# A change to a kernel

A Trainium2 kernel in raw Bass. Each change is traced through the code before it is run; then its result is given, and at the end why.

## The kernel

This version passes the check below. Parts that the changes do not touch are left out, as marked.

~~~python
from contextlib import ExitStack
import numpy as np
import concourse.bass as bass
from concourse import mybir
ALU = mybir.AluOpType
ACT = mybir.ActivationFunctionType
AX = mybir.AxisListType
F32 = mybir.dt.float32
BF16 = mybir.dt.bfloat16
F16 = mybir.dt.float16
I32 = mybir.dt.int32
I16 = mybir.dt.int16
U32 = mybir.dt.uint32
P = 128
EPS = 1e-5
FAR = 1.0e6
FP4_MAX, FP8_MAX, BLOCK = 6.0, 448.0, 16
FP8_TINY = 2.0 ** -9
FP8_NORM = 2.0 ** -6
FINE = 2.0 ** -14
GRID = 1.5 * 2.0 ** 32
# ... lines 22 to 24 left out
class Steps:
    def __init__(self, eng, sem):
        self.eng, self.sem, self.n, self.i, self.per, self.start = eng, sem, 0, None, 0, 0
    def enter(self, i, per):
        self.i, self.per, self.start = i, per, self.n
    def leave(self, times):
        assert self.n - self.start == self.per, (self.n - self.start, self.per)
        self.n = self.start + self.per * times
        self.i = None
    def put(self, ins):
        ins.then_inc(self.sem, 1)
        self.n += 1
        return self.n
    def need(self, n=None):
        n = self.n if n is None else n
        self.eng.wait_ge(self.sem, n if self.i is None else self.i * self.per + n)
    def link(self, ins):
        self.put(ins)
        self.need()
def two_layers_kernel(nc, x, itok, ctxT, ctxO, mask, w_redT, wgT, W1, b1, W2, b2,
                      WqT, bq, WkT, bk, WvT, bv, bvc, WoT, bo, gate_w, up_w, down_w, s_in, s_in_down, out):
    NT, D = x.shape
    NB, S = ctxT.shape[1], ctxT.shape[3]
    DC = D // P
# ... lines 49 to 62 left out
    C_LG, C_MR, C_ID = D, D + E2, D + E2 + 2
    R2 = NT + P
    NSL = -(-((NT + E2 * (P - 1)) // P) // 8) * 8
# ... lines 66 to 72 stand in the diff
    FF = gate_w.shape[1] * P
    FT = FF // P
    KW = 64
# ... lines 76 to 81 left out
    with es:
        def sb(name, shape, dt=F32, stack=es):
            return stack.enter_context(nc.sbuf_tensor(name, shape, dt))
# ... lines 85 to 88 left out
        bank = [es.enter_context(nc.psum_tensor(f"bank{i}", [P, 512], F32)) for i in range(2)]
# ... lines 90 to 93 left out
        identb = sb("identb", [P, P], BF16)
        ones = sb("ones", [P, P])
        before = sb("before", [P, P])
# ... lines 97 to 205 left out
        ec = ExitStack()
        X2 = sb("X2", [P, NXT, D], F32, ec)
        st2 = sb("st2", [P, NXT, 6], F32, ec)
        mv2 = sb("mv2", [P, NXT, 2], F32, ec)
        sd2 = sb("sd2", [P, NXT], F32, ec)
        rs2 = sb("rs2", [P, NXT], F32, ec)
        nm2 = sb("nm2", [P, NXT], F32, ec)
        gmx = sb("gmx", [P, 12], F32, ec)
        wraw = sb("wraw", [P, 3, FT * D], F32, ec)
        gT = sb("gT", [P, DC, FF], BF16, ec)
# ... lines 216 to 221 stand in the diff
        ctxo = sb("ctxo", [P, D], F32, ec2)
        ctxoT = sb("ctxoT", [P, DC, P], F32, ec2)
        fo = sb("fo", [P, D], F32, ec2)
# ... lines 225 to 228 left out
        V = sb("V", [P, 2, NH * VW], F32, eg)
# ... lines 230 to 240 left out
        nS = [sb(f"nS{h}", [P, NH, KW], F32, en) for h in range(2)]
        nM = [sb(f"nM{h}", [P, NH], F32, en) for h in range(2)]
# ... lines 243 to 245 left out
        ec2.close()
        NQ = 2 * FF
        hh = [sb(f"hh{h}", [P, NQ], F32, ec) for h in range(2)]
# ... lines 249 to 256 stand in the diff
        xqT = sb("xqT", [P, 4, DC, P], BF16, ec)
        hqT = sb("hqT", [P, 2, FT, P], BF16, ec)
        yo = sb("yo", [P, 2, 2, D], F32, ec)
        ec.close()
# ... lines 261 to 263 left out
        NBX, NBH = 4 * D // BLOCK, 2 * NQ // BLOCK
# ... lines 265 to 271 left out
        def top(a):
            return a.bitcast(BF16).rearrange("p (n t) -> p n t", t=2)[:, :, 1]
# ... lines 274 to 302 left out
        n_kc, n_va, n_bo, n_subv = s_cke, s_cve, s_wo, s_sub
        n_S, n_add, n_max, n_sub, n_exp, n_pT, n_pTe, n_pv = [sem(n) for n in ("n_S", "n_add", "n_max", "n_sub", "n_exp", "n_pT", "n_pTe", "n_pv")]
        n_cn, n_cT, n_cTe, n_wo, n_fin = [sem(n) for n in ("n_cn", "n_cT", "n_cTe", "n_wo", "n_fin")]
        s_wl, s_wmx, s_war, s_wq, s_wT, s_wTe = [sem(n) for n in ("s_wl", "s_wmx", "s_war", "s_wq", "s_wT", "s_wTe")]
# ... lines 307 to 309 left out
        s_h, s_gs, s_nm2, s_x4 = sem("s_h"), sem("s_gs"), sem("s_nm2"), sem("s_x4")
# ... lines 311 to 317 left out
        def _(sp):
            def load_expert(e):
                sp.dma_start(W1s[:, bass.ds(e, 1)], W1[:, bass.ds(e, 1)]).then_inc(s_w, 16)
                sp.dma_start(W2s[:, bass.ds(e, 1)], W2[:, bass.ds(e, 1)]).then_inc(s_w, 16)
# ... lines 322 to 332 left out
            sp.dma_start(b1s[:], b1.rearrange("e h -> (e h)").partition_broadcast(P).rearrange("p (e h) -> p e h", e=E2)).then_inc(s_w, 16)
            sp.dma_start(b2s[:], b2.rearrange("e h -> (e h)").partition_broadcast(P).rearrange("p (e h) -> p e h", e=E2)).then_inc(s_w, 16)
# ... lines 335 to 349 left out
            for e in range(0, E2, 2):
                r = sp.value_load(zi[0:1, e:e + 1], min_val=0, max_val=E2 * R2)
                sp.dma_start(rows_d[bass.ds(r, P), :], zeros[:]).then_inc(s_zd, 16)
# ... lines 353 to 357 left out
            def load_group(g, h):
                for u in range(4):
                    r = sp.value_load(b_row[0:1, bass.ds(g * 4 + u, 1)], min_val=0, max_val=E2 * R2)
                    sp.dma_start(row[h][:, u, :], rows_d[bass.ds(r, P), :]).then_inc(s_ld[h], 16)
# ... lines 362 to 375 left out
            sp.dma_start(gmx[:, 6:7], s_in.partition_broadcast(P)).then_inc(s_wl, 16)
            sp.dma_start(gmx[:, 7:8], s_in_down.partition_broadcast(P)).then_inc(s_wl, 16)
            for n, w in enumerate((gate_w, up_w, down_w)):
                sp.dma_start(wraw[:, n, :], w.rearrange("p t d -> p (t d)")).then_inc(s_wl, 16)
# ... lines 380 to 387 left out
        def _(pool):
# ... lines 389 to 421 left out
            def gather(g):
                pool.sem_inc(s_idle, 1)
                for u in range(count1(g)):
                    pool.indirect_dma_start(xg[g % NXG][:, u, :], None, x,
                                            bass.IndirectOffsetOnAxis(ap=idxu[:, 4 * g + u:4 * g + u + 1], axis=0)).then_inc(s_gath[g % NXG], 16)
            def scatter(g):
                pool.wait_ge(s_pos, g + 1)
                pool.sem_inc(s_idle, 1)
# ... lines 430 to 443 left out
            with pool.Fori(0, NG2 // 2) as i:
                for h in range(2):
                    for u in range(4):
                        pool.wait_ge(s_x2, i * 8 + (h * 4 + u + 1))
                        pool.sem_inc(s_idle, 1)
# ... lines 449 to 453 left out
                pool.wait_ge(s_sc2[h], 64 * (NG2 // 2))
            pool.memset(mv2[:], 0.0)
            pool.memset(X2[:, 0:1, :], 0.0)
# ... lines 457 to 462 stand in the diff
                    st.link(pool.memset(nVB[h][0:KW, :, VW - 1], 1.0))
                    st.link(pool.memset(nVB[h][KW:2 * KW, :, 2 * VW - 1], 1.0))
                    pool.sem_inc(s_kbz, 1)
                def context(b):
                    pool.tensor_copy(nCB[:], ctxs[:, bass.ds(b, 2), :, S - KW:S].rearrange("p b c s -> p c b s")).then_inc(n_cb, 1)
                def subtract(b, q):
                    pool.wait_ge(n_max, b * 2 + (q + 1))
                    pool.sem_inc(s_idle, 1)
                    for m in range(POOLED):
                        ins = pool.tensor_scalar(nS[q][:, m, :], nS[q][:, m, :], nM[q][:, m:m + 1], None, ALU.subtract)
                    ins.then_inc(n_sub, 1)
                def batch(b, p=None):
                    subtract(b, 0)
                    if p is not None:
                        pool.wait_ge(n_kv, p)
                        context(b + 3)
                    subtract(b, 1)
                context(0)
# ... lines 481 to 489 stand in the diff
                pool.sem_inc(s_cv, 1)
                with pool.Fori(0, NB) as b:
# ... lines 492 to 499 stand in the diff
            act.wait_ge(s_const, N_CONST)
            act.activation(tscr[:], epsc[:], ACT.Sqrt)
            act.wait_ge(s_pe0, 2)
            act.activation(rnorm[:, 0, :], bank[7][:, 0:E2], ACT.Sqrt).then_inc(s_sq0, 1)
            act.wait_ge(s_gw, 1)
            for c in range(DC):
                ins = act.copy(ctxs[:, 0:NB, c, S:S + E2], gwp[:, c, 0:E2].unsqueeze(1).broadcast_to([P, NB, E2]))
            ins.then_inc(s_gwc, 1)
            for b in range(2):
                act.wait_ge(s_ge1, b + 1)
                act.copy(gexT[:, b, :], bank[4 + b]).then_inc(s_get, 1)
# ... lines 511 to 541 left out
            for e in range(1, E2, 2):
                r = act.value_load(zi[0:1, e:e + 1], min_val=0, max_val=E2 * R2)
                act.dma_start(rows_d[bass.ds(r, P), :], zeros[:]).then_inc(s_zd, 16)
            act.activation(tscr[:], tscr[:], ACT.Gelu)
            def scores_rows(g, h):
                act.wait_ge(s_dl, g + 1)
                act.activation(th[:], dl[:], ACT.Tanh, scale=0.5).then_inc(s_th, 1)
                for p in range(2):
                    act.wait_ge(s_tb, g * 2 + (p + 1))
                    act.copy(xt[h][:, 2 * p:2 * p + 2].rearrange("p u c t -> p (u c t)"), bank[p][:]).then_inc(s_xtb, 1)
            scores_rows(0, 0)
            with act.Fori(0, NG2 // 2) as i:
                for h in range(2):
# ... lines 555 to 558 left out
                    def hidden_out(u):
                        act.wait_ge(s_ht, g * 4 + (u + 1))
                        act.copy(hidT[:, u % 2].rearrange("p c t -> p (c t)"), bank[4 + u % 2][:]).then_inc(s_hte, 1)
# ... lines 562 to 572 left out
            act.wait_ge(s_cst, 1)
            act.activation(sd2[:, 0:5], mv2[:, 0:5, 1], ACT.Sqrt, bias=epsc[:, 0:1]).then_inc(s_csd, 1)
            def other_rows():
# ... lines 576 to 581 stand in the diff
            act.wait_ge(s_flag, 1)
            narrow = act.value_load(flag[0:1, 0:1], min_val=0, max_val=1)
            with act.If(narrow == 1):
                def rows_norm(bt):
                    act.wait_ge(n_ct, bt)
                    for q in range(2):
                        t = bt * 2 + (q + 1)
                        act.activation(xn3[:, q, :], X2[:, bass.ds(t, 1), :].rearrange("p o d -> p (o d)"), ACT.Identity,
                                       bias=nm2[:, bass.ds(t, 1)], scale=rs2[:, bass.ds(t, 1)]).then_inc(n_xn, 1)
                def rows_out(bt):
                    act.wait_ge(n_ct, bt + 1)
                    act.copy(xt3[:].rearrange("p c s -> p (c s)"), bank[6][:]).then_inc(n_xt, 1)
# ... lines 594 to 599 left out
                def values_out(b, q):
                    act.wait_ge(n_cT, b * 2 + (q + 1))
                    act.copy(ctxoT[:].rearrange("p c q -> p (c q)"), bank[0][:, 0:DC * P]).then_inc(n_cTe, 1)
                def exps(b, q):
                    for k in (1, 0):
                        act.wait_ge((n_sub, n_subv)[k], b * 2 + (q + 1))
# ... lines 606 to 608 left out
                def probs_out(b, q):
                    act.wait_ge(n_pT, b * 2 + (q + 1))
                    act.copy(nPT[q][:], turned).then_inc(n_pTe, 1)
# ... lines 612 to 618 left out
                def context_out(b, h, first=False):
                    if not first:
                        act.wait_ge(n_pv, b * 2 - 2)
                    V4 = bank[1][KW * h:KW * h + KW, D:2 * D].rearrange("p (n t w) -> p n t w", t=2, w=HD)
                    for t in range(2):
                        ins = act.copy(nVB[h][KW * t:KW * t + KW, :, VW * t:VW * t + HD], V4[:, :, t, :])
                    ins.then_inc(n_va, 1)
                def batch(b, h, first=False, second=False, p=None, last=False, end=False):
# ... lines 627 to 632 stand in the diff
                            rows_norm(b + 2)
                    if not end:
# ... lines 635 to 644 stand in the diff
                        keys_out(p)
                    if not end:
                        exps(b, 1)
# ... lines 648 to 671 left out
            with act.Else():
                other_rows()
                with act.Fori(0, NB) as b:
                    act.wait_ge(s_ct, b + 1)
                    act.copy(xt3[:].rearrange("p c s -> p (c s)"), bank[0][:]).then_inc(s_cxt, 1)
# ... lines 677 to 680 left out
                    for j in range(2 * NC4):
# ... lines 682 to 684 left out
                        for k in range(2):
                            ins = act.copy(pt[:, 4 * k:4 * k + 4, :].rearrange("p k q -> p (k q)"), bank[5 + k][:])
                        ins.then_inc(s_pTe, 1)
                        if j % NC4 == NC4 - 1:
# ... lines 689 to 694 stand in the diff
            act.activation(tscr[:], tscr[:], ACT.Silu)
            def rows_norm(g):
                for u in range(4):
                    t = g * 4 + (u + 1)
                    ins = act.activation(x4[:, u, :], X2[:, bass.ds(t, 1), :].rearrange("p o d -> p (o d)"), ACT.Identity,
                                         bias=nm2[:, bass.ds(t, 1)], scale=rs2[:, bass.ds(t, 1)])
                ins.then_inc(s_x4, 1)
                act.wait_ge(s_x4, g + 1)
                act.activation(absx, top(x4[:].rearrange("p u d -> p (u d)")), ACT.Abs).then_inc(s_ax, 1)
            def rows_half(g):
                act.wait_ge(s_vx, g + 1)
# ... lines 706 to 717 stand in the diff
            def silu(t, u, first=False):
                for k in range(2):
# ... lines 720 to 722 left out
                    act.activation(sil[:, u % 2, k * 512:(k + 1) * 512], bank[2 + k][:], ACT.Silu,
                                   scale=gmx[:, 8:9]).then_inc(s_sil, 1)
# ... lines 725 to 728 left out
            def hidden_half(g, p):
                act.wait_ge(s_vh, g * 2 + (p + 1))
                act.mul(hf[p][:], top(wraw[:, p, :]), ABOVE).then_inc(s_fh, 1)
            act.wait_ge(s_gs, 1)
# ... lines 733 to 735 left out
            for u in range(4):
                silu(u, u, first=u < 2)
# ... lines 738 to 747 stand in the diff
            def group(i, first=False, last=False):
                t = i * 4 + 4
# ... lines 750 to 780 left out
        def _(pe):
# ... lines 782 to 917 left out
            pe.transpose(bank[6][0:8, 0:P], bound[:], ident[:]).then_inc(s_bndT, 1)
            pe.wait_ge(s_bnd, 2)
# ... lines 920 to 925 stand in the diff
                    if not first:
                        pe.wait_ge(n_qe, bt)
# ... lines 928 to 931 left out
                def keys_values(p, first=False):
                    pe.wait_ge(n_cb, p + 1)
                    if not first:
                        pe.wait_ge(n_va, p * 2)
# ... lines 936 to 965 left out
                def probs_in(b, q, last=False):
                    pe.wait_ge(n_exp, b * 2 + (q + 1))
                    pe.wait_ge(n_add, b * 2 + (q + 1 if last else q + 2))
# ... lines 969 to 973 left out
                def weigh(b, h, q, first=False):
                    pe.wait_ge(n_pTe, b * 2 + (q + 1))
                    if q == 0:
                        pe.wait_ge(n_va, b + 1)
# ... lines 978 to 997 left out
                    ins.then_inc(n_wo, 1)
                def batch(b, h, first=False, p=None, last=False, end=False):
# ... lines 1000 to 1013 stand in the diff
                        project_turn(b - 1, 1)
                    if not last and not end and b is not NB - 2:
# ... lines 1016 to 1023 stand in the diff
                        weigh(b, h, 0, first=first)
                keys_values(0, first=True)
                rows_in(0, first=True)
                queries(0)
                for c in range(DC):
                    ins = pe.matmul(bank[7][:, 0:D], bvcS[:, c:c + 1].broadcast_to([P, P]), WoS[:, c, :], start=c == 0, stop=c == DC - 1)
# ... lines 1030 to 1041 left out
            with pe.Else():
                with pe.Fori(0, NB) as b:
# ... lines 1044 to 1079 left out
                    for j in range(2 * NC4):
# ... lines 1081 to 1099 left out
                        if c == NC4 - 1:
# ... lines 1101 to 1103 left out
                            ins.then_inc(s_cT, 1)
                            pe.wait_ge(s_cTe, b * 2 + (q + 1))
                            for k in range(DC):
# ... lines 1107 to 1124 stand in the diff
                    for c in range(DC):
                        ins = pe.transpose(bank[0][:].bitcast(BF16)[:, (u * DC + c) * P:(u * DC + c + 1) * P],
                                           xq[:, u, c * P:(c + 1) * P], identb[:])
# ... lines 1128 to 1136 left out
            def up(t, u, first=False):
                for k in range(2):
                    if not first:
                        pe.wait_ge(s_h, 2 * t + (k - 1))
                    for c in range(DC):
                        ins = pe.matmul(bank[4 + k][:], xqT[:, u, c, :], uT[:, c, k * 512:(k + 1) * 512],
                                        start=c == 0, stop=c == DC - 1)
                    ins.then_inc(s_um, 1)
            x_in(0)
            pe.wait_ge(s_xqe, 1)
# ... lines 1147 to 1159 stand in the diff
                    ins = pe.transpose(bank[(6, 0, 6, 6)[u]][:].bitcast(BF16)[:, c * P:(c + 1) * P],
                                       hq[u // 2][:, ((u % 2) * FT + c) * P:((u % 2) * FT + c + 1) * P], identb[:])
                ins.then_inc(s_hT, 1)
# ... lines 1163 to 1199 left out
        def _(v):
            st = Steps(v, s_v)
            tt, ts, red = v.tensor_tensor, v.tensor_scalar, v.tensor_reduce
            def bc(ap, n):
                return ap.unsqueeze(2).broadcast_to([ap.shape[0], ap.shape[1], n])
# ... lines 1205 to 1213 left out
            tt(ohs[:], bm(iota_c[:, 0:E1], 2), bc(itf[:], E1), ALU.is_equal).then_inc(s_dv0, 1)
# ... lines 1215 to 1218 left out
            ts(wredT_s[:], wredT_s[:], wmean[:, 1:2], None, ALU.subtract).then_inc(s_cen, 1)
# ... lines 1220 to 1273 left out
            def stats1(g):
# ... lines 1275 to 1278 left out
                v.sem_inc(s_idle, 1)
# ... lines 1280 to 1292 left out
            def row_stats(g):
# ... lines 1294 to 1298 left out
                v.sem_inc(s_idle, 1)
# ... lines 1300 to 1305 left out
            def choice(g):
# ... lines 1307 to 1310 left out
                v.sem_inc(s_idle, 1)
# ... lines 1312 to 1314 left out
                v.sem_inc(s_idle, 1)
# ... lines 1316 to 1320 left out
                tt(ohb[:, 0:m], oh[:, 0:m], bc(valid[:, 4 * g:4 * g + m], E2), ALU.mult).then_inc(s_oh, 1)
# ... lines 1322 to 1382 left out
            def next_rows(g, h, idx):
# ... lines 1384 to 1386 left out
                tt(dl[:], R[:, :, C_LG:C_LG + E2], bc(lmx[:], E2), ALU.subtract).then_inc(s_dl, 1)
                for u in range(4):
                    ts(xn0[:, u, :], R[:, u, 0:D], R[:, u, C_MR:C_MR + 1], R[:, u, C_MR + 1:C_MR + 2],
                       ALU.subtract, ALU.mult).then_inc(s_xb, 1)
            def next_scores(g, h):
# ... lines 1392 to 1402 left out
                v.sem_inc(s_idle, 1)
# ... lines 1404 to 1440 left out
            red(bound[:, 2:3], boundc[:], AX.X, ALU.max).then_inc(s_bnd, 1)
            v.drain().then_inc(s_bdone, 1)
            v.wait_ge(s_bndT, 1)
            red(boundm[:], bank[6][0:8, 0:P], AX.X, ALU.max).then_inc(s_bnd, 1)
# ... lines 1445 to 1457 left out
            def all_rows(done):
                v.sem_inc(s_idle, 1)
                for t in range(1, NTILE + 1):
                    ins = v.bn_aggr(mv2[:, t, :], st2[:, t, :])
                ins.then_inc(done, 1)
            v.wait_ge(s_bdone, 3)
            v.wait_ge(s_kbz, 1)
            def some_stats(k, steps):
                v.wait_ge(s_cx[k], 16)
                v.sem_inc(s_idle, 1)
# ... lines 1468 to 1470 left out
                v.sem_inc(s_idle, 1)
# ... lines 1472 to 1474 left out
            def inverse_rows(part, steps):
                v.wait_ge(s_csd, part + 1)
                r = (slice(0, 5), slice(5, NXT))[part]
                steps.link(v.reciprocal(rs2[:, r], sd2[:, r]))
                v.scalar_tensor_tensor(nm2[:, r], mv2[:, r, 0], -1.0, rs2[:, r], ALU.mult, ALU.mult).then_inc(s_nm2, 1)
            some_stats(0, st)
            def normed(out_, t):
                src = X2[:, bass.ds(t + 1, 1), :].rearrange("p o d -> p (o d)")
                if len(out_.shape) == 3:
                    src = src.rearrange("p (b k) -> p b k", k=BLOCK)
# ... lines 1485 to 1495 stand in the diff
                def keys_in(p, b, h):
                    v.wait_ge(n_kc, p + 1)
                    tt(nKB[h][:].rearrange("p c (t s) -> p c t s", t=2), nK[:, :, h, :].unsqueeze(2).broadcast_to([P, DC, 2, KW]),
                       own2[:].unsqueeze(1).unsqueeze(3).broadcast_to([P, DC, 2, KW]), ALU.mult).then_inc(n_kb, 1)
                def masked(b, q):
# ... lines 1501 to 1512 stand in the diff
                    stn.link(v.reciprocal(rsum[:], O3[:, :, HD]))
                    tt(nC[q][:].rearrange("p (h w) -> p h w", w=HD), O3[:, :, 0:HD], bc(rsum[:], HD),
                       ALU.mult).then_inc(n_cn, 1)
                def add_rows(b, q):
                    v.wait_ge(n_wo, b * 2 + (q + 1))
                    stn.link(tt(fo[:], bank[0][:, D:2 * D], boS[:], ALU.add))
                    xr = X2[:, bass.ds(b * 2 + (q + 1), 1), :].rearrange("p o d -> p (o d)")
                    tt(xr, fo[:], xr, ALU.add).then_inc(n_fin, 1)
                def new_stats(b, q):
                    v.wait_ge(n_fin, b * 2 + (q + 2))
                    return v.bn_stats(st2[:, bass.ds(b * 2 + (q + 1), 1), :].rearrange("p o w -> p (o w)"),
                                      X2[:, bass.ds(b * 2 + (q + 1), 1), :].rearrange("p o d -> p (o d)"))
# ... lines 1525 to 1531 left out
                masked(0, 0)
                shift(0, 0)
                for k in range(3, 6):
                    some_stats(k, stn)
                keys_in(0, 1, 1)
                masked(0, 1)
                shift(0, 1)
# ... lines 1539 to 1570 stand in the diff
                    divide(b, q)
                    add_rows(b, q)
                    ins = new_stats(b, q)
                stn.link(ins)
                all_rows(s_dst)
            with v.Else():
                stg = Steps(v, s_vg)
# ... lines 1578 to 1581 left out
                with v.Fori(0, NB) as b:
# ... lines 1583 to 1585 left out
                    for n in range(DC):
                        v.wait_ge(s_ck, b * DC + (n + 1))
                        v.scalar_tensor_tensor(KB[:, n, :].rearrange("p (h s) -> p h s", h=HG), bm(bank[1 + n][:, 0:S], HG),
                                               bkS[:, n:n + 1], bc(ownh[:], S), ALU.add, ALU.mult).then_inc(s_cke, 1)
# ... lines 1590 to 1593 left out
                    for j in range(2 * NC4):
# ... lines 1595 to 1604 left out
                        tt(sm[:, j % 2], sm[:, j % 2], bc(nm[:, j % 2, :], S), ALU.subtract).then_inc(s_sub, 1)
                        if c == NC4 - 1:
                            v.wait_ge(s_pv, b * 8 + (j + 1))
                            O3 = bank[7][:, 0:NH * VW].rearrange("p (h w) -> p h w", w=VW)
                            stg.link(v.reciprocal(rsum[:], O3[:, :, HD]))
                            tt(ctxo[:].rearrange("p (h w) -> p h w", w=HD), O3[:, :, 0:HD], bc(rsum[:], HD), ALU.mult).then_inc(s_cn, 1)
                            v.wait_ge(s_wo, b * 2 + (q + 1))
                            stg.link(tt(fo[:], bank[1][:, 0:D], boS[:], ALU.add))
# ... lines 1613 to 1619 stand in the diff
                stg.link(ins)
                all_rows(s_dst)
            v.drain().then_inc(s_cdone, 1)
            v.wait_ge(s_cdone, 4)
            v.wait_ge(s_dsd, 1)
# ... lines 1625 to 1700 stand in the diff
                n = BLOCK // 2
                a = a.rearrange("p (t k b) -> p t k b", t=t, k=BLOCK)
# ... lines 1703 to 1731 left out
            def hidden_scaled(p):
                tt(blocks(wraw[:, p, :], 2), blocks(hh[p][:], 2), each_block(inv4[:, pair_c[p]], 2), ALU.mult).then_inc(s_vh, 1)
# ... lines 1734 to 1743 left out
            def hidden_quantised(p):
                tt(blocks(hq[p][:], 2), blocks(hf[p][:], 2), each_block(scb[:, pair_c[p]], 2), ALU.mult).then_inc(s_hq, 1)
            def product(t, u):
                for k in range(2):
                    v.wait_ge(s_sil, 2 * t + (k + 1))
                    v.wait_ge(s_um, 2 * t + (k + 1))
                    o = (u % 2) * FF + k * 512
                    v.scalar_tensor_tensor(hh[u // 2][:, o:o + 512], bank[4 + k][:], gmx[:, 11:12],
                                           sil[:, u % 2, k * 512:(k + 1) * 512], ALU.mult, ALU.mult).then_inc(s_h, 1)
            def results(g, ks=(0, 1)):
                for k in ks:
                    v.wait_ge(s_dn, g * 4 + (2 * k + 2))
                    v.wait_ge(s_out[k], g * 16 + 16)
                    v.scalar_tensor_tensor(yo[:, k], bank[(1, 7)[k]][:].rearrange("p (t d) -> p t d", t=2), gmx[:, 10:11],
                                           X2[:, bass.ds(g * 4 + (2 * k + 1), 2), :], ALU.mult, ALU.add).then_inc(s_y, 2)
            def group(g, later):
# ... lines 1760 to 1780 left out
                product(t + 2, 2)
                hidden_quantised(1)
                product(t + 3, 3)
                if later:
                    results(g - 1, (1,))
            rows_sizes(0)
# ... lines 1787 to 1796 stand in the diff
                group(i + 1, True)
                st.leave(NTILE // 4 - 2)
# ... lines 1799 to 1810 left out
def kernel(x, itok_S_0_31, ctx_1024, mask_1x1xSxS2_fk1, L0_ffn_w_red, L0_ffn_wg, L0_ffn_W1, L0_ffn_b1, L0_ffn_W2,
# ... lines 1812 to 1817 left out
    B, S, D = x.shape
    NH, HD = 16, D // 16
    FF = L1_ffn_gate_w.shape[0]
# ... lines 1821 to 1829 left out
    def part(a, axis):
# ... lines 1831 to 1865 left out
    args = [nc.dram_tensor(f"in_{k}", a.shape, mybir.dt.from_np(a.dtype), kind="ExternalInput").ap()
            for k, a in arrays.items()]
    args.append(nc.dram_tensor("out", (B * S, D), F32, kind="ExternalOutput").ap())
# ... lines 1869 to 1873 left out
~~~

## The check

Each version is built for the chip and then run in the instruction-level simulator with its race detector on. The run must end, and the outputs must be finite and agree with the reference within bounds. A version can fail by a data race, a semaphore race, a deadlock, NaN or inf, wrong values, a read of memory that it has not written, or a refusal by the build. The simulator fills memory that was never written with NaN and refuses most reads of bytes that still belong to an earlier tile.

## Change 1, to the kernel above

~~~diff
--- before.py
+++ after.py
@@ -66,7 +66,8 @@
     NG2 = NSL // 4
     NSX = NSL + 8
     NH = 16
-    POOLED = 9
+    POOLED = 7
+    SLOTS = 8
     HD = D // NH
     VW = HD + 1
     NC4 = NH // 4
@@ -216,6 +217,13 @@
         uT = sb("uT", [P, DC, FF], BF16, ec)
         dT = sb("dT", [P, FT, D], BF16, ec)
         ec2 = ExitStack()
+        NWB = 3 * FT * D // BLOCK
+        wq = sb("wq", [P, 3 * FT * D], BF16, ec2)
+        wblk = sb("wblk", [P, 6, NWB], F32, ec2)
+        wblkb = sb("wblkb", [P, NWB], BF16, ec2)
+        wt = sb("wt", [P, 3 * FT * D // SLOTS], F32, ec2)
+        wb1 = sb("wb1", [P, 3 * FT * D // SLOTS], F16, ec2)
+        wb2 = sb("wb2", [P, 3 * FT * D // SLOTS], F16, ec2)
         xn3 = sb("xn3", [P, 2, D], F32, ec2)
         xt3 = sb("xt3", [P, DC, S], F32, ec2)
         rsum = sb("rsum", [P, NH], F32, ec2)
@@ -249,8 +257,6 @@
         qb1 = sb("qb1", [P, NQ], F16, ec)
         qb2 = sb("qb2", [P, NQ], F16, ec)
         hq = [sb(f"hq{h}", [P, NQ], BF16, ec) for h in range(2)]
-        blk = sb("blk", [P, 6, 3 * NQ // BLOCK], F32, ec)
-        blkb = sb("blkb", [P, 3 * NQ // BLOCK], BF16, ec)
         sil = sb("sil", [P, 2, FF], F32, ec)
         x4 = sb("x4", [P, 4, D], F32, ec)
         xq = sb("xq", [P, 4, D], BF16, ec)
@@ -457,6 +463,9 @@
             pool.memset(X2[:, NTILE + 1:NXT, :], 0.0).then_inc(s_kbz, 1)
             pool.wait_ge(s_flag, 1)
             narrow = pool.value_load(flag[0:1, 0:1], min_val=0, max_val=1)
+            def weight_maxima():
+                pool.wait_ge(s_wmx, 1)
+                pool.partition_all_reduce(gmx[:, 3:6], gmx[:, 0:3], P, bass.bass_isa.ReduceOp.max).then_inc(s_war, 1)
             with pool.If(narrow == 1):
                 for h in range(2):
                     st.link(pool.memset(nVB[h][:], 0.0))
@@ -481,9 +490,14 @@
                 pool.wait_ge(n_kv, 1)
                 context(2)
                 batch(0)
-                with pool.Fori(0, NB // 2 - 2) as i:
-                    batch(i * 2 + 1, p=i + 2)
-                    batch(i * 2 + 2)
+                batch(1, p=2)
+                pool.wait_ge(n_sub, 4)
+                pool.sem_inc(n_sub, 1)
+                pool.sem_inc(n_sub, 1)
+                weight_maxima()
+                with pool.Fori(0, NB // 2 - 3) as i:
+                    batch(i * 2 + 3, p=i + 3)
+                    batch(i * 2 + 4)
                 for b in range(NB - 3, NB):
                     batch(b)
             with pool.Else():
@@ -492,8 +506,7 @@
                     pool.wait_ge(s_cv, b + 1)
                     pool.tensor_copy(cb[:], ctxs[:, bass.ds(b, 1), :, 0:S].rearrange("p o c s -> p (o c) s")).then_inc(s_cb, 1)
                 pool.wait_ge(s_cv, NB + 1)
-            pool.wait_ge(s_wmx, 1)
-            pool.partition_all_reduce(gmx[:, 3:6], gmx[:, 0:3], P, bass.bass_isa.ReduceOp.max).then_inc(s_war, 1)
+                weight_maxima()
             pool.drain().then_inc(s_cdone, 1)
         @block.scalar
         def _(act):
@@ -576,6 +589,10 @@
                 act.wait_ge(s_cst, NTILE // 4)
                 act.activation(sd2[:, 5:NXT], mv2[:, 5:NXT, 1], ACT.Sqrt, bias=epsc[:, 0:1]).then_inc(s_csd, 1)
                 act.activation(tscr[:], tscr[:], ACT.Exp)
+            def weights_out(t):
+                act.wait_ge(s_wT, t + 1)
+                to = (gT[:, :, 0:512], gT[:, :, 512:1024], uT[:, :, 0:512], uT[:, :, 512:1024], dT[:, :, 0:P], dT[:, :, P:2 * P])[t]
+                act.copy(to, bank[(1, 6)[t % 2]][:].bitcast(BF16).rearrange("p (c o) -> p c o", c=DC if t < 4 else FT)).then_inc(s_wTe, 1)
             act.wait_ge(s_cw, 16 * 10)
             act.mul(bq4[:], bqS[:], 0.25).then_inc(s_add, 1)
             act.wait_ge(s_add, 1)
@@ -627,6 +644,10 @@
                     if not first:
                         probs_out(b - 1, 1)
                         values_out(b - 1, 0)
+                    if last:
+                        weights_out(0)
+                    if end:
+                        weights_out(3)
                     if not last and not end:
                         queries_out(b + 1, 1 - h)
                         if b is not NB - 2:
@@ -635,10 +656,17 @@
                         exps(b, 0)
                     if not last and not end:
                         context_out(b + 1, 1 - h, first=first)
+                    if last:
+                        weights_out(1)
                     if not first:
                         values_out(b - 1, 1)
                     if not end:
                         probs_out(b, 0)
+                    if last:
+                        weights_out(2)
+                    if end:
+                        weights_out(4)
+                        weights_out(5)
                     if not last and not end and b is not NB - 2:
                         rows_out(b + 2)
                     if p is not None:
@@ -689,6 +717,8 @@
                             act.wait_ge(s_cT, b * 2 + (j // NC4 + 1))
                             act.copy(ctxoT[:].rearrange("p c q -> p (c q)"), bank[0][:, 0:DC * P]).then_inc(s_cTe, 1)
                 act.wait_ge(s_fin, 2 * NB)
+                for t in range(6):
+                    weights_out(t)
             act.drain().then_inc(s_cdone, 1)
             act.wait_ge(s_dst, 1)
             act.activation(sd2[:], mv2[:, :, 1], ACT.Sqrt, bias=epsc[:, 0:1]).then_inc(s_dsd, 1)
@@ -706,12 +736,6 @@
                 act.mul(xf, top(x4[:].rearrange("p u d -> p (u d)")), ABOVE).then_inc(s_fx, 1)
             act.wait_ge(s_nm2, 3)
             rows_norm(0)
-            for n in range(2):
-                for k in range(2):
-                    act.wait_ge(s_wT, 2 * n + k + 1)
-                    ins = act.copy((gT, uT)[n][:, :, k * 512:(k + 1) * 512],
-                                   bank[k][:].bitcast(BF16).rearrange("p (c o) -> p c o", c=DC))
-                    ins.then_inc(s_wTe, 1)
             def x_out(g):
                 act.wait_ge(s_xqT, g + 1)
                 act.copy(xqT[:].rearrange("p u c t -> p (u c t)"), bank[0][:].bitcast(BF16)).then_inc(s_xqe, 1)
@@ -738,10 +762,6 @@
                 if u:
                     hidden_size(u - 1, u - 1)
             hidden_size(3, 3)
-            for t in range(DC):
-                act.wait_ge(s_wT, 4 + t + 1)
-                act.copy(dT[:, :, t * P:(t + 1) * P], bank[t][:].bitcast(BF16)
-                         .rearrange("p (c o) -> p c o", c=FT)).then_inc(s_wTe, 1)
             def hidden_out(g, u):
                 act.wait_ge(s_hT, g * 4 + (u + 1))
                 act.copy(hqT[:, u % 2].rearrange("p c t -> p (c t)"), bank[(6, 0, 6, 6)[u]][:].bitcast(BF16)).then_inc(s_hTe, 1)
@@ -920,6 +940,18 @@
             pe.transpose(bank[6][0:1, P:P + 8], boundm[:], ident[0:8, 0:8]).then_inc(s_bndT, 1)
             pe.wait_ge(s_flag, 1)
             narrow = pe.value_load(flag[0:1, 0:1], min_val=0, max_val=1)
+            def weights_in(r):
+                if r == 0:
+                    pe.wait_ge(s_wq, SLOTS)
+                if r >= 2:
+                    pe.wait_ge(s_wTe, r - 1)
+                for m in range(8):
+                    if r < 4:
+                        o, d = (m % DC * 4 + m // DC) * P, r * 8 * P + m * P
+                    else:
+                        o, d = m * P, r * 8 * P + m * P
+                    ins = pe.transpose(bank[(1, 6)[r % 2]][:].bitcast(BF16)[:, o:o + P], wq[:, d:d + P], identb[:])
+                ins.then_inc(s_wT, 1)
             with pe.If(narrow == 1):
                 def rows_in(bt, first=False):
                     pe.wait_ge(n_xn, bt * 2 + 2)
@@ -1000,14 +1032,23 @@
                     if not first:
                         probs_in(b - 1, 1, last=end)
                         project_turn(b - 1, 0)
+                    if end:
+                        weights_in(3)
                     if not last and not end:
                         queries(b + 1)
                     if not first:
                         project(b - 1, 0)
+                    if last:
+                        pe.wait_ge(n_va, NB)
+                        weights_in(0)
                     if not end:
                         score(b, h, 1, first=first)
                     if not first:
                         weigh(b - 1, 1 - h, 1)
+                    if last:
+                        weights_in(1)
+                    if end:
+                        weights_in(4)
                     if not end:
                         probs_in(b, 0)
                     if not first:
@@ -1016,8 +1057,12 @@
                         rows_in(b + 2)
                     if p is not None:
                         keys_values(p)
+                    if end:
+                        weights_in(5)
                     if not first:
                         project(b - 1, 1)
+                    if last:
+                        weights_in(2)
                     if not last and not end:
                         score(b + 1, 1 - h, 0)
                     if not end:
@@ -1107,18 +1152,10 @@
                                 ins = pe.matmul(bank[1][:, 0:D], ctxoT[:, k, :], WoS[:, k, :], start=k == 0, stop=k == DC - 1)
                             ins.then_inc(s_wo, 1)
                 pe.wait_ge(s_fin, 2 * NB)
+                for t in range(6):
+                    weights_in(t)
             pe.drain().then_inc(s_cdone, 1)
-            for n in range(2):
-                pe.wait_ge(s_wq, n + 1)
-                for k in range(2):
-                    if n:
-                        pe.wait_ge(s_wTe, k + 1)
-                    for c in range(DC):
-                        for t in range(4):
-                            o, d = (c * 4 + t) * P, ((4 * k + t) * DC + c) * P
-                            ins = pe.transpose(bank[k][:].bitcast(BF16)[:, o:o + P], hq[n % 2][:, d:d + P], identb[:])
-                    ins.then_inc(s_wT, 1)
-            pe.wait_ge(s_wTe, 4)
+            pe.wait_ge(s_wTe, 6)
             def x_in(g):
                 pe.wait_ge(s_xq, g + 1)
                 for u in range(4):
@@ -1147,13 +1184,6 @@
             for u in range(4):
                 gate(u, u, first=u == 0)
                 up(u, u, first=u == 0)
-            pe.wait_ge(s_wq, 3)
-            for t in range(DC):
-                for c in range(FT):
-                    ins = pe.transpose(bank[t][:].bitcast(BF16)[:, c * P:(c + 1) * P],
-                                       hq[0][:, (t * FT + c) * P:(t * FT + c + 1) * P], identb[:])
-                ins.then_inc(s_wT, 1)
-            pe.wait_ge(s_wTe, 6)
             def hidden_in(i, u):
                 pe.wait_ge(s_hq, i * 2 + (u // 2 + 1))
                 for c in range(FT):
@@ -1485,11 +1515,67 @@
                 return ts(out_, src,
                           mv2[:, bass.ds(t + 1, 1), 0:1].rearrange("p o d -> p (o d)"), rs2[:, bass.ds(t + 1, 1)],
                           ALU.subtract, ALU.mult)
-            def weight_sizes():
-                v.wait_ge(s_wl, 16 * 5)
+            spans = [slice(n * NWB // 3, (n + 1) * NWB // 3) for n in range(3)]
+            tiles = (4 * FT, 4 * FT, DC)
+            amax, e8, m8_, sc8, inv8, tmp = (wblk[:, k] for k in range(6))
+            def weight_sizes(steps, ns):
+                for n in ns:
+                    ins = red(amax[:, spans[n]].rearrange("p (t b) -> p t b", t=tiles[n]),
+                              wraw[:, n, :].rearrange("p (t k b) -> p t b k", t=tiles[n], k=BLOCK), AX.X, ALU.max,
+                              apply_absolute_value=True)
+                steps.link(ins)
+            def weight_maxima():
                 for n in range(3):
-                    ins = red(gmx[:, n:n + 1], wraw[:, n, :], AX.X, ALU.max, apply_absolute_value=True)
+                    ins = red(gmx[:, n:n + 1], amax[:, spans[n]], AX.X, ALU.max)
                 ins.then_inc(s_wmx, 1)
+            def weight_scales(steps):
+                v.wait_ge(s_war, 1)
+                steps.link(v.reciprocal(gmx[:, 3:6], gmx[:, 3:6]))
+                steps.link(ts(gmx[:, 3:6], gmx[:, 3:6], FP8_MAX * FP4_MAX, None, ALU.mult))
+                for n in range(3):
+                    ins = ts(tmp[:, spans[n]], amax[:, spans[n]], 1.0 / FP4_MAX, gmx[:, 3 + n:4 + n], ALU.mult, ALU.mult)
+                steps.link(ins)
+                steps.link(ts(amax, tmp, FP8_MAX, None, ALU.min))
+                steps.link(ts(e8.bitcast(I32), amax.bitcast(I32), 0x7F800000, None, ALU.bitwise_and))
+                steps.link(ts(m8_, e8, FP8_NORM, 1.5 * 2.0 ** 20, ALU.max, ALU.mult))
+            def weight_inverses(steps):
+                steps.link(tt(tmp, amax, m8_, ALU.add))
+                steps.link(tt(sc8, tmp, m8_, ALU.subtract))
+                steps.link(ts(tmp, sc8, FP8_TINY, None, ALU.max))
+                steps.link(v.reciprocal(inv8, tmp))
+                ts(wblkb[:], sc8, 1.0 / FINE, None, ALU.mult)
+                for n in range(3):
+                    ins = ts(inv8[:, spans[n]], inv8[:, spans[n]], gmx[:, 3 + n:4 + n], FINE, ALU.mult, ALU.mult)
+                steps.link(ins)
+            def activation_scales(steps):
+                steps.link(ts(gmx[:, 8:10], gmx[:, 3:5], gmx[:, 6:7], None, ALU.mult))
+                steps.link(ts(gmx[:, 10:11], gmx[:, 5:6], gmx[:, 7:8], None, ALU.mult))
+                steps.link(v.reciprocal(gmx[:, 8:11], gmx[:, 8:11]))
+                steps.link(ts(gmx[:, 11:12], gmx[:, 9:10], gmx[:, 7:8], 1.0 / FP4_MAX, ALU.mult, ALU.mult))
+                v.sem_inc(s_gs, 1)
+            NGU, NDN = 2 * FT * D // SLOTS, FT * D // SLOTS
+            TGU, BDN = 8 * FT // SLOTS, D * FT // DC // BLOCK // SLOTS
+            def weight_part(buf):
+                return (buf[:, 0:NGU].rearrange("p (t k b) -> p t k b", t=TGU, k=BLOCK),
+                        buf[:, NGU:NGU + NDN].rearrange("p (t k b) -> p t k b", t=DC, k=BLOCK))
+            def weight_slot(k, a):
+                return (a[:, 0:2 * FT * D][:, bass.ds(k * NGU, NGU)].rearrange("p (t k b) -> p t k b", t=TGU, k=BLOCK),
+                        a[:, 2 * FT * D:3 * FT * D].rearrange("p (t k b) -> p t k b", t=DC, k=BLOCK)[:, :, :, bass.ds(k * BDN, BDN)])
+            def weight_blocks(k, a):
+                gu = a[:, 0:2 * NWB // 3][:, bass.ds(k * (NGU // BLOCK), NGU // BLOCK)].rearrange("p (t b) -> p t b", t=TGU)
+                dn = a[:, spans[2]].rearrange("p (t b) -> p t b", t=DC)[:, :, bass.ds(k * BDN, BDN)]
+                return [x.unsqueeze(2).broadcast_to([P, x.shape[1], BLOCK, x.shape[2]]) for x in (gu, dn)]
+            def weight_scaled(k, steps):
+                for to, src, m in zip(weight_part(wt), weight_slot(k, wraw[:].rearrange("p n d -> p (n d)")), weight_blocks(k, inv8)):
+                    ins = tt(to, src, m, ALU.mult)
+                steps.link(ins)
+                steps.link(ts(wb1[:], top(wt[:]), FP4_MAX * FINE, -FP4_MAX * FINE, ALU.min, ALU.max))
+            def weight_rounded(k, steps):
+                steps.link(ts(wb1[:].bitcast(I16), wb1[:].bitcast(I16), 1, None, ALU.bitwise_or))
+                steps.link(ts(wb2[:].bitcast(I16), wb1[:].bitcast(I16), GRID, GRID, ALU.add, ALU.subtract))
+                for to, src, m in zip(weight_slot(k, wq), weight_part(wb2), weight_blocks(k, wblkb)):
+                    ins = tt(to, src, m, ALU.mult)
+                ins.then_inc(s_wq, 1)
             with v.If(narrow == 1):
                 stn = Steps(v, s_vn)
                 v.wait_ge(s_kbz, 3)
@@ -1501,12 +1587,16 @@
                     v.wait_ge(n_S, b * 2 + (q + 1))
                     tt(nS[q][:].rearrange("p (k m) s -> p k m s", k=4), scored.rearrange("p k (m s) -> p k m s", m=4),
                        maskS[:, q, S - KW:S].unsqueeze(1).unsqueeze(1).broadcast_to([P, 4, 4, KW]), ALU.add).then_inc(n_add, 1)
-                def shift(b, q):
+                def shift(b, q, full=False):
                     v.wait_ge(n_add, b * 2 + (q + 1))
-                    red(nM[q][:], nS[q][:], AX.X, ALU.max).then_inc(n_max, 1)
-                    v.wait_ge(n_max, b * 2 + (q + 1))
-                    rest = nS[q][:, POOLED:NH, :]
-                    tt(rest, rest, bc(nM[q][:, POOLED:NH], KW), ALU.subtract).then_inc(n_subv, 1)
+                    if full:
+                        stn.link(red(nM[q][:], nS[q][:], AX.X, ALU.max))
+                        v.sem_inc(n_max, 1)
+                    else:
+                        red(nM[q][:], nS[q][:], AX.X, ALU.max).then_inc(n_max, 1)
+                        v.wait_ge(n_max, b * 2 + (q + 1))
+                    own = slice(0 if full else POOLED, NH)
+                    tt(nS[q][:, own, :], nS[q][:, own, :], bc(nM[q][:, own], KW), ALU.subtract).then_inc(n_subv, 1)
                 def divide(b, q):
                     v.wait_ge(n_pv, b * 2 + (q + 1))
                     O3 = bank[7][:, 0:NH * VW].rearrange("p (h w) -> p h w", w=VW)
@@ -1539,32 +1629,46 @@
                 for k in range(6, NTILE // 4):
                     some_stats(k, stn)
                 inverse_rows(1, stn)
+                v.wait_ge(s_wl, 16 * 5)
+                weight_sizes(stn, (0, 1))
                 masked(1, 0)
                 v.wait_ge(n_fin, 1)
-                with v.Fori(0, NB // 2 - 1) as i:
-                    stn.enter(i, 8)
-                    for b, h, p in ((i * 2 + 1, 1, i + 1), (i * 2 + 2, 0, i + 1)):
-                        divide(b - 1, 0)
-                        shift(b, 0)
-                        keys_in(p, b + 1, 1 - h)
-                        add_rows(b - 1, 0)
-                        new_stats(b - 1, 0)
-                        masked(b, 1)
-                        divide(b - 1, 1)
-                        shift(b, 1)
-                        add_rows(b - 1, 1)
-                        new_stats(b - 1, 1)
-                        masked(b + 1, 0)
-                    stn.leave(NB // 2 - 1)
+                def batch(b, h, p, full=False, between=None, behind=None):
+                    divide(b - 1, 0)
+                    shift(b, 0, full)
+                    keys_in(p, b + 1, 1 - h)
+                    if between:
+                        between()
+                    add_rows(b - 1, 0)
+                    masked(b, 1)
+                    new_stats(b - 1, 0)
+                    divide(b - 1, 1)
+                    shift(b, 1, full)
+                    if behind:
+                        behind()
+                    add_rows(b - 1, 1)
+                    masked(b + 1, 0)
+                    new_stats(b - 1, 1)
+                batch(1, 1, 1, between=lambda: weight_sizes(stn, (2,)), behind=weight_maxima)
+                batch(2, 0, 1, full=True)
+                batch(3, 1, 2, behind=lambda: weight_scales(stn))
+                batch(4, 0, 2, between=lambda: weight_inverses(stn), behind=lambda: activation_scales(stn))
+                with v.Fori(0, SLOTS // 2) as i:
+                    stn.enter(i, 8 + 2 * 4)
+                    batch(i * 2 + 5, 1, i + 3, between=lambda: weight_scaled(i * 2, stn), behind=lambda: weight_rounded(i * 2, stn))
+                    batch(i * 2 + 6, 0, i + 3, between=lambda: weight_scaled(i * 2 + 1, stn),
+                          behind=lambda: weight_rounded(i * 2 + 1, stn))
+                    stn.leave(SLOTS // 2)
+                batch(NB - 3, 1, NB // 2 - 1)
+                batch(NB - 2, 0, NB // 2 - 1)
                 b = NB - 1
                 divide(b - 1, 0)
                 shift(b, 0)
                 add_rows(b - 1, 0)
+                masked(b, 1)
                 new_stats(b - 1, 0)
-                masked(b, 1)
                 divide(b - 1, 1)
                 shift(b, 1)
-                weight_sizes()
                 add_rows(b - 1, 1)
                 new_stats(b - 1, 1)
                 for q in range(2):
@@ -1613,7 +1717,15 @@
                             xr = X2[:, bass.ds(b * 2 + (q + 1), 1), :].rearrange("p o d -> p (o d)")
                             tt(xr, fo[:], xr, ALU.add).then_inc(s_fin, 1)
                     stg.leave(NB)
-                weight_sizes()
+                v.wait_ge(s_wl, 16 * 5)
+                weight_sizes(stg, range(3))
+                weight_maxima()
+                weight_scales(stg)
+                weight_inverses(stg)
+                activation_scales(stg)
+                for k in range(SLOTS):
+                    weight_scaled(k, stg)
+                    weight_rounded(k, stg)
                 v.wait_ge(s_fin, 2 * NB)
                 for t in range(1, NTILE + 1):
                     ins = v.bn_stats(st2[:, t, :], X2[:, t, :])
@@ -1625,76 +1737,6 @@
             st.link(v.reciprocal(rs2[:], sd2[:]))
             st.link(ts(rs2[:], rs2[:], gmx[:, 6:7], 1.0 / FP4_MAX, ALU.mult, ALU.mult))
             v.scalar_tensor_tensor(nm2[:], mv2[:, :, 0], -1.0, rs2[:], ALU.mult, ALU.mult).then_inc(s_nm2, 1)
-            def scales(parts):
-                n, spans = 0, []
-                for src, nt, nb, gs in parts:
-                    spans.append(slice(n, n + nt * nb))
-                    n += nt * nb
-                amax, e8, m8_, sc8, inv8, tmp = (blk[:, r, 0:n] for r in range(6))
-                for (src, nt, nb, gs), o in zip(parts, spans):
-                    ins = red(amax[:, o].rearrange("p (t b) -> p t b", t=nt), src.rearrange("p t k b -> p t b k"),
-                              AX.X, ALU.max, apply_absolute_value=True)
-                st.link(ins)
-                for (src, nt, nb, gs), o in zip(parts, spans):
-                    ins = ts(tmp[:, o], amax[:, o], 1.0 / FP4_MAX, gs, ALU.mult, ALU.mult)
-                st.link(ins)
-                st.link(ts(amax, tmp, FP8_MAX, None, ALU.min))
-                st.link(ts(e8.bitcast(I32), amax.bitcast(I32), 0x7F800000, None, ALU.bitwise_and))
-                st.link(ts(m8_, e8, FP8_NORM, 1.5 * 2.0 ** 20, ALU.max, ALU.mult))
-                st.link(tt(tmp, amax, m8_, ALU.add))
-                st.link(tt(sc8, tmp, m8_, ALU.subtract))
-                st.link(ts(tmp, sc8, FP8_TINY, None, ALU.max))
-                st.link(v.reciprocal(inv8, tmp))
-                ts(blkb[:, 0:n], sc8, 1.0 / FINE, None, ALU.mult)
-                for (src, nt, nb, gs), o in zip(parts, spans):
-                    ins = ts(inv8[:, o], inv8[:, o], gs, FINE, ALU.mult, ALU.mult)
-                st.link(ins)
-            def values(*parts, fill=None):
-                room = ((qb1[:], qb2[:]), (wraw[:, 2, 0:NQ // 2].bitcast(F16), wraw[:, 2, NQ // 2:NQ].bitcast(F16)))
-                last = [None, None]
-                def each(op):
-                    for k, (dst, src, a, nt, nb, o, read, done) in enumerate(parts):
-                        if last[k]:
-                            st.need(last[k])
-                        n = nt * nb * BLOCK
-                        last[k] = st.put(op(parts[k], room[k][0][:, 0:n], room[k][1][:, 0:n]))
-                def v4(ap, part):
-                    return ap.rearrange("p (t k b) -> p t k b", t=part[3], k=BLOCK)
-                def spread(ap, part):
-                    nt, nb, o = part[3:6]
-                    return (ap[:, o:o + nt * nb].rearrange("p (t b) -> p t b", t=nt).unsqueeze(2)
-                            .broadcast_to([P, nt, BLOCK, nb]))
-                each(lambda q, b1, b2: tt(v4(q[2], q), q[1], spread(blk[:, 4], q), ALU.mult))
-                each(lambda q, b1, b2: ts(b1, top(q[2]), FP4_MAX * FINE, -FP4_MAX * FINE, ALU.min, ALU.max))
-                if fill:
-                    fill(0)
-                each(lambda q, b1, b2: ts(b1.bitcast(I16), b1.bitcast(I16), 1, None, ALU.bitwise_or))
-                for q in parts:
-                    if q[6]:
-                        v.sem_inc(q[6], 1)
-                if fill:
-                    fill(1)
-                each(lambda q, b1, b2: ts(b2.bitcast(I16), b1.bitcast(I16), GRID, GRID, ALU.add, ALU.subtract))
-                if fill:
-                    fill(2)
-                for k, q in enumerate(parts):
-                    st.need(last[k])
-                    tt(v4(q[0], q), v4(room[k][1][:, 0:q[3] * q[4] * BLOCK], q), spread(blkb[:], q), ALU.mult).then_inc(q[7], 1)
-                    if fill and k == 0:
-                        fill(3)
-            v.wait_ge(s_war, 1)
-            st.link(v.reciprocal(gmx[:, 3:6], gmx[:, 3:6]))
-            st.link(ts(gmx[:, 3:6], gmx[:, 3:6], FP8_MAX * FP4_MAX, None, ALU.mult))
-            weights = [(wraw[:, n, :].rearrange("p (t k b) -> p t k b", t=nt, k=BLOCK), nt, FT * D // nt // BLOCK,
-                        gmx[:, 3 + n:4 + n]) for n, nt in enumerate((4 * FT, 4 * FT, DC))]
-            scales(weights)
-            for n in range(2):
-                values((hq[n][:], weights[n][0], hh[0][:], *weights[n][1:3], NQ // BLOCK * n, None, s_wq))
-            st.link(ts(gmx[:, 8:10], gmx[:, 3:5], gmx[:, 6:7], None, ALU.mult))
-            st.link(ts(gmx[:, 10:11], gmx[:, 5:6], gmx[:, 7:8], None, ALU.mult))
-            st.link(v.reciprocal(gmx[:, 8:11], gmx[:, 8:11]))
-            st.link(ts(gmx[:, 11:12], gmx[:, 9:10], gmx[:, 7:8], 1.0 / FP4_MAX, ALU.mult, ALU.mult))
-            v.sem_inc(s_gs, 1)
             for k in range(2):
                 v.sem_inc(s_out[k], 16)
             def halves(a, temps, t, nb, out_):
@@ -1787,10 +1829,8 @@
             block_scales(rows_c)
             rows_scaled()
             rows_quantised(0)
-            v.wait_ge(s_wT, 2)
-            values((hq[0][:], weights[2][0], wraw[:, 0, :], *weights[2][1:3], 2 * NQ // BLOCK, None, s_wq),
-                   fill=lambda u: product(u, u))
-            v.wait_ge(s_wT, 6)
+            for u in range(4):
+                product(u, u)
             group(0, False)
             with v.Fori(0, NTILE // 4 - 2) as i:
                 st.enter(i, 19)
~~~

### Trace

1. Hunks in diff order.
- POOLED goes 9 to 7; SLOTS=8 is new.
- `ec2` gains wq, wblk, wblkb, wt, wb1, wb2; blk and blkb leave `ec`.
- Pool: batch 2 is replaced by two `sem_inc(n_sub)`; the all-reduce moves to that place, or into Else.
- ACT: `weights_out(t)` on banks 1/6 into gT, uT, dT, placed in the last and end batches; the old copies go.
- PE: `weights_in(r)` from wq into banks 1/6; the old transposes go.
- DVE: weight quantising in slots on s_wmx, s_war, s_wq, s_gs; `shift(full)`; batch loop unrolled and reordered; `scales`/`values` removed; plain `product(u, u)`.

2. Shapes. `dT[:, :, P:2 * P]` and `gT[:, :, 512:1024]` give D=256, DC=2, FF=1024, FT=8, so FT*D=2048. The DVE batches are 1-4, then 5..12 in four trips, then NB-3 and NB-2. Do they tile the range? Only with NB=16 (13, 14, then 15). `FAR`-style constants do not give NB, but `weight_sizes` aside, `range(6, NTILE // 4)` with two tiles per batch gives 6..7 at NB=16. NB itself is defined by an input shape not printed.

3. keys_in p: the old loop gave p=(b+1)//2. New: b=1,2 give 1; 3,4 give 2; b=5 gives i+3=3; b=12 gives 6; b=13,14 give 7. They match. Pool: batch(1,p=2) calls context(4); the loop runs NB//2-3=5 trips, b=3 with p=3 calls context(6), last trip i=4 b=11 with p=7 calls context(14), then b=12; then 13..15. Same contexts as before.

4. Step counts. `stn.enter(i, 8 + 2 * 4)`. Per batch, two divides and two add_rows give 4 links, 8 for two. weight_scaled has 2 links, weight_rounded 2; two slots give 8. Sum 16, so the assert in `leave` holds.

5. Is n_sub consistent after skipping batch 2? Pool batches 0 and 1 bring it to 4; `pool.wait_ge(n_sub, 4)` then two increments give 6; batch 3 gives 7, 8. ACT waits `b * 2 + (q + 1)` =5, 6 for batch 2. Those increments come before DVE has subtracted anything. Can ACT read rows 0..6 too soon? `exps` runs `for k in (1, 0)`, waiting n_subv first, and `shift(full=True)` attaches n_subv to the subtract of all rows, so the n_subv wait closes it.

6. n_max: full mode links the reduction, then `v.sem_inc(n_max, 1)`, so the count is 6 after batch 2. Pool's batch 3 waits 7. The link also guards the same-engine read of nM, which the Trainium skill's Vector page says the DRAIN does not guard. nM[q] overwritten in batch 2 against Pool's read in batch 1: masked(2,q) waits n_S, and PE's probs of batch 1 wait n_exp, behind ACT's n_sub wait. Part of that path (score's body) is left out.

7. Does the all-reduce hang? Pool waits s_wmx 1; DVE raises it in batch 1 after `shift(1, 1)`, which needs no later Pool work. DVE waits s_war in batch 3 behind `shift(3, 1)`; Pool has queued the reduction before batch 3's subtract. No cycle. `v.wait_ge(s_wl, 16 * 5)` is now early; SP's preceding waits (lines 362-375) are left out.

8. Slot geometry: NGU=512, NDN=256, wt=768. TGU=8 tiles of 16x4=64 elements: 512. BDN=2048/2/16/8=8; 2x16x8=256. Gate/up blocks per slot: 512/16=32, from columns k*32 of 256, as t=8, b=4. Down: spans[2]=256:384, t=2, b=64, slice of 8. k=7 ends at 4096, at 256 and at 64. All of wq is written by eight slots.

9. DVE hazards in the slots. wt, wb1 and wb2 are each read after a link. wb2 is rewritten in the next slot behind three links. wblkb is written before the linked inv8 step; tmp is reread only after links; weight_maxima reads amax after the link in weight_sizes. e8, m8_, sc8 follow the old links.

10. Transposes. m=(t*2+c), o=(c*4+t)*128, d=r*1024+m*128; the old d was ((4k+t)*2+c)*128 in tensor n, with r=2n+k: equal. For r=4,5, d=4096+(r-4)*1024+m*128, the down part. Eight transposes of 128 bf16 fill 2 KiB, one bank. ACT's destinations are [P,2,512] and [P,8,128]; they agree. PE waits s_wq 8, raised by slot 7 in DVE batch 12, before PE's batch 15 needs it.

11. Banks. Bank 1 holds values; `pe.wait_ge(n_va, NB)` awaits all 16 context_out copies (batch 0 plus b+1 up to 15). Bank 6 holds `rows_out`; rows_in(bt) waits `n_qe, bt`, suggesting queries also leave from there. weights_in(1) follows score(15,·), whose Q operand must already be evacuated; its own wait is left out. Banks 0 and 7 serve ctxoT/fo and O3, and are not touched. r>=2 waits s_wTe r-1: r=2 needs out(0), r=3 out(1), r=4 out(2), r=5 out(3), each the same bank's last reader.

12. Does the tail cross-wait? PE batch 15: probs_in(14,1), turn(14,0), project(14,0), in(0), score, weigh(14,1), in(1), probs_in(15,0), turn(14,1), project(14,1), in(2), weigh(15,0). ACT: probs_out(14,1), values_out(14,0), out(0), exps(15,0), out(1), values_out(14,1), probs_out(15,0), out(2), exps(15,1). in(0) needs nothing after values_out(14,0); out(1) follows in(1), which needs no exps; in(2) needs only out(0); weigh(15,0) needs probs_out(15,0), ahead of out(2).
End batch PE: probs_in, turn(15,0), in(3), project, weigh, in(4), turn(15,1), in(5), project(15,1). ACT: probs_out, values_out(15,0), out(3), values_out(15,1), out(4), out(5). in(5) needs out(3). It runs through.

13. DVE reorder: masked now precedes new_stats; new_stats waits n_fin for its own add_rows, and `fo` is rewritten only after that wait. shift(b,1) waits n_add.

14. Removed waits. DVE's `s_wT` 2 and 6 guarded hq while it carried weights; it no longer does. wq lies under hh after `ec2.close()`: readers drain into s_cdone and DVE waits 4 before writing. ACT's x4 write waits s_nm2 3, behind it. PE's bank 0 write in x_in waits s_xq, also behind it. gT/uT/dT reads wait `s_wTe, 6`. s_gs comes after the linked gmx steps.

15. Else: PE and ACT wait s_fin 2*NB, then pair in/out; DVE computes all slots without waiting on them; Pool waits s_wmx after its loop. It closes.

16. Space: ec2 grows by 12288+9216+768+3072+3072=28416 bytes per partition. ec loses 9984. The total cannot be formed from the printed lines.

17. No fault is found. The riskiest new access is PE's overwrite of bank 6 by weights_in(1) beside the unseen query evacuation; bank 1 is closed by `pe.wait_ge(n_va, NB)`, and the early n_sub increments by the n_subv wait. Remaining doubts are space and SP's hidden waits. The forecast is a pass.

Verdict before the run: it passes the check (chance of passing: 77 in 100).

### Result

The version passed the check. It also gave the right result on a Trainium2 chip.

## Why change 1 passed

A near version failed with a semaphore race:

~~~text
SemaphoreRace: Pool (I-999) increments semaphore 215:n_sub from 4 to 5 and is not ordered after Activation (I-1600)'s wait for it >= 3, which can be met by Pool (I-987) (incremented it to 3) and also by this update: on hardware the wait may pass after either.
~~~

From that version to this one:

~~~diff
--- before.py
+++ after.py
@@ -492,4 +492,5 @@
                 batch(0)
                 batch(1, p=2)
+                pool.wait_ge(n_sub, 4)
                 pool.sem_inc(n_sub, 1)
                 pool.sem_inc(n_sub, 1)
~~~

The delicate place is Pool's skipped batch 2, where two bare `pool.sem_inc(n_sub, 1)` stand in for two subtractions. `subtract` attaches its increment to a compute instruction. The Trainium skill's PSUM page says that a semaphore operation runs on the sequencer, which waits only for earlier instructions to be dispatched.

Without a wait, a bare increment could therefore land while batch 1's subtractions still run. ACT's wait for `n_sub` >= 3 in `exps` (b=1, q=0) could then pass before rows 0 to 6 of `nS[0]` are finished.

The near version lacks only `pool.wait_ge(n_sub, 4)`, and the message says this: Pool's increment from 4 to 5 is not ordered after ACT's wait >= 3, which I-987 or this update can meet. I-987 is likely `subtract(1, 0)`.

With the line, all four real increments have landed before a bare one issues, so the waits up to 4 are met by real subtractions only. The waits for 5 and 6 may pass early. In batch 2, `shift(b, q, full)` has the Vector engine subtract all heads and raise `n_subv`, which `exps` awaits first.

The rule, that every increment able to meet a wait must be one that the wait counts, or be ordered after the wait or after the increments that it counts, comes from the message and the pass of this version; the reason on the chip comes from the skill page. The near version on a chip: not run.

The trace in hindsight. The forecast was right. Step 5 came nearest: it counted `n_sub` to 4 and then 6, and closed ACT's waits for 5 and 6 by the `n_subv` wait. It never asked whether the bare increments could meet the earlier waits, such as >= 3 for batch 1, and step 17 credits the `n_subv` wait alone; the role of `pool.wait_ge(n_sub, 4)` was missed.

Steps 6, 7, 11 and 16 rested partly on left-out lines, and step 11 guessed how queries leave bank 6. The pass settles the doubts about space, SP's loads and bank 6 for the simulator, and the chip run gave the right result.

To carry over. When compute instructions that raised a semaphore are replaced by bare sequencer increments, check that a wait or an explicit drain on the same engine first covers its own earlier compute increments on that semaphore, or that the bare increments are ordered after the waits that count those, and check the waits before the replaced ones as well as those they feed.
